# A change to a kernel

A Trainium2 kernel in raw Bass. Each change is traced through the code before it is run; then its result is given, and at the end why.

## The inputs

The reference program's inputs, by name, type and shape:

~~~text
r_dense_features: float32 [2048, 128]
ids: int32 [2048, 26]
tbl_0: float32 [125000, 128]
tbl_1: float32 [12500, 128]
tbl_2: float32 [1000, 128]
tbl_3: float32 [1250, 128]
tbl_4: float32 [1000, 128]
tbl_5: float32 [1000, 128]
tbl_6: float32 [1000, 128]
tbl_7: float32 [12500, 128]
tbl_8: float32 [1250, 128]
tbl_9: float32 [12500, 128]
tbl_10: float32 [1000, 128]
tbl_11: float32 [12500, 128]
tbl_12: float32 [1250, 128]
tbl_13: float32 [1250, 128]
tbl_14: float32 [12500, 128]
tbl_15: float32 [1250, 128]
tbl_16: float32 [1250, 128]
tbl_17: float32 [1250, 128]
tbl_18: float32 [1250, 128]
tbl_19: float32 [12500, 128]
tbl_20: float32 [12500, 128]
tbl_21: float32 [12500, 128]
tbl_22: float32 [1250, 128]
tbl_23: float32 [1000, 128]
tbl_24: float32 [1000, 128]
tbl_25: float32 [1000, 128]
W_top1: float32 [607, 512]
b_top1: float32 [512]
W_top2: float32 [512, 256]
b_top2: float32 [256]
W_top3: float32 [256, 1]
~~~

## The kernel

This version passes the check below.

~~~python
import concourse.bass as bass
from concourse import mybir
from contextlib import ExitStack
BATCH = 2048
P = 128
NUM_TABLES = 26
F = NUM_TABLES + 1
FM = F - 1
PAIRS = F * FM // 2
LOOKED_UP = (4, 5, 6, 10, 23, 24)
GATHERED = tuple(f for f in range(NUM_TABLES) if f not in LOOKED_UP)
ORDER = (0,) + tuple(1 + f for f in GATHERED + LOOKED_UP)
X = len(LOOKED_UP)
NG = len(GATHERED)
ROWS = 1000
KT = 8
KP = ROWS // KT
B = 32
TILES = 4
GROUPS = BATCH // (P * TILES)
ALL_TILES = GROUPS * TILES
GS = P * TILES
QUADS = P // 4
DUO_SAMPLES = 2 * P
CHUNKS = ((0, 1, 2), (3, 4, 5))
HALF = 2
TB = 4
NB = -(-NG // TB)
BATCH_SIZES = tuple(min(TB, NG - b * TB) for b in range(NB))
QB = 4
GB = QUADS // QB
ZC = [(c, min(P, PAIRS - c)) for c in range(0, PAIRS, P)]
PAIR_AT = [sum(FM - k for k in range(i)) for i in range(F)]
H1, H2 = 512, 256
H1C, H2C = H1 // P, H2 // P
USE_DENSE = H1C
USE_L2 = USE_DENSE + 1
USE_L3 = USE_L2 + H2C
USES = USE_L3 + 1
assert USES % 2 == 0 and NB % 2 == 1 and sum(len(c) for c in CHUNKS) == X
def counts(value):
    return not isinstance(value, int) or value > 0
def dlrm_kernel(nc, dense, ids_tiles, ids_rows, gathered_tables, looked_up_tables, w1, b1, w2, b2, w3,
                identity_c, row_numbers_c, out):
    f32 = mybir.dt.float32
    f32r = mybir.dt.float32r
    i32 = mybir.dt.int32
    ALU = mybir.AluOpType
    RELU = mybir.ActivationFunctionType.Relu
    ctx = ExitStack()
    with ctx:
        def sb(name, shape, dt=f32):
            return ctx.enter_context(nc.sbuf_tensor(name, shape, dt))
        def bank(name):
            return ctx.enter_context(nc.psum_tensor(name, [P, 512], f32))
        def sem(name):
            return ctx.enter_context(nc.semaphore(name))
        identity = sb("identity", [P, P])
        row_numbers = sb("row_numbers", [KP, KT])
        indices = sb("indices", [P, TILES, NUM_TABLES], i32)
        ids = [sb(f"ids{h}", [P, HALF, DUO_SAMPLES], i32) for h in range(2)]
        rows = sb("rows", [P, 2, NG, P])
        dense_rows = sb("dense_rows", [P, 2, P])
        table_hi = sb("table_hi", [KP, X, KT * P], f32r)
        table_lo = sb("table_lo", [KP, X, KT * P], f32r)
        onehot = sb("onehot", [KP, 2, KT, DUO_SAMPLES], f32r)
        rows_t = sb("rows_t", [P, TILES, QUADS, 4, B])
        dots = sb("dots", [P, QUADS, FM])
        turned = sb("turned", [P, FM, B])
        pairs = sb("pairs", [P, PAIRS])
        pairs_t = sb("pairs_t", [P, len(ZC), GS])
        dense_t = sb("dense_t", [P, GS])
        h1_t = sb("h1_t", [P, H1C, GS])
        h2_t = sb("h2_t", [P, H2C, GS])
        w1_sb = sb("w1_sb", [P, 1 + len(ZC), H1])
        w2_sb = sb("w2_sb", [P, H1C, H2])
        w3_sb = sb("w3_sb", [P, H2C])
        b1_sb = sb("b1_sb", [P, H1C])
        b2_sb = sb("b2_sb", [P, H2C])
        y_sb = sb("y_sb", [P, ALL_TILES])
        w1_dense2 = pairs_t[:, 2, :]
        staged = [h1_t[0:KP, 0:2, :].rearrange("p c n -> p (c n)"),
                  h1_t[0:KP, 2:4, :].rearrange("p c n -> p (c n)"),
                  pairs_t[0:KP, 0:2, :].rearrange("p c n -> p (c n)")]
        STAGED = len(staged)
        transpose_banks = [bank(f"transpose_bank{i}") for i in range(2)]
        lookup_banks = [bank(f"lookup_bank{i}") for i in range(2)]
        dots_banks = [bank(f"dots_bank{i}") for i in range(2)]
        layer_banks = [bank(f"layer_bank{i}") for i in range(2)]
        identity_loaded = sem("identity_loaded")
        numbers_loaded = sem("numbers_loaded")
        weights_loaded = sem("weights_loaded")
        table_staged = [sem(f"table_staged{s}") for s in range(STAGED)]
        hi_made = sem("hi_made")
        lo_made = sem("lo_made")
        memory_cleared = sem("memory_cleared")
        dense_weights_summed = sem("dense_weights_summed")
        indices_loaded = [sem(f"indices_loaded{t}") for t in range(TILES)]
        ids_loaded = [sem(f"ids_loaded{h}") for h in range(2)]
        dense_loaded = sem("dense_loaded")
        gathers_begun = sem("gathers_begun")
        gathered = [[sem(f"gathered{s}_{b}") for b in range(NB)] for s in range(2)]
        onehot_made = sem("onehot_made")
        looked_up = sem("looked_up")
        lookup_stored = sem("lookup_stored")
        transposed = sem("transposed")
        transposed_stored = sem("transposed_stored")
        dense_stored = sem("dense_stored")
        dots_done = sem("dots_done")
        dots_stored_act = sem("dots_stored_act")
        dots_stored_dve = sem("dots_stored_dve")
        dots_turned = sem("dots_turned")
        pairs_packed = sem("pairs_packed")
        pairs_transposed = sem("pairs_transposed")
        pairs_t_stored = sem("pairs_t_stored")
        layer_done = sem("layer_done")
        layer_stored = sem("layer_stored")
        out_stored = sem("out_stored")
        def looked_up_before(g, t, k=0):
            return (g * 2 + t // 2) * X + (len(CHUNKS[0]) if t % 2 else 0) + k
        def lookup_slot(t, k):
            return looked_up_before(0, t, k) % 2
        def uses_before(g, t):
            return 2 + (g * 2 + t // 2) * USES
        SHIFTS = (-1, -2, USES - 2, USES - 3)
        def after(g, t):
            return (g, t + 1) if t + 1 < TILES else (g + 1, 0)
        BESIDE = ((2, 3), (4,), (), ())
        LAST = (GROUPS - 1, TILES - 1)
        block = ctx.enter_context(nc.Block())
        @block.sync
        def _(sp):
            def load_indices(g, t):
                tile = g * TILES + t
                if counts(tile - 3):
                    sp.wait_ge(transposed, (tile - 3) * NB)
                sp.dma_start(indices[:, t, :], ids_tiles[bass.ds(tile, 1), :, :].rearrange("a p f -> p (a f)")
                             ).then_inc(indices_loaded[t], 16)
            def load_dense(g, t):
                duo = g * 2 + t // 2
                if counts(duo):
                    sp.wait_ge(dense_stored, duo)
                sp.dma_start(dense_rows[:],
                             dense[bass.ds(duo * DUO_SAMPLES, DUO_SAMPLES), :].rearrange("(t p) d -> p t d", p=P)
                             ).then_inc(dense_loaded, 16)
            def load_ids(g, t, h):
                tables = CHUNKS[t % 2][h * HALF:(h + 1) * HALF]
                before = looked_up_before(g, t)
                made = before if h else before - len(CHUNKS[(t + 1) % 2]) + HALF
                if counts(made):
                    sp.wait_ge(onehot_made, made)
                sp.dma_start(ids[h][:, 0:len(tables), :],
                             ids_rows[tables[0]:tables[-1] + 1,
                                      bass.ds(g * GS + (t // 2) * DUO_SAMPLES, DUO_SAMPLES)]
                             .partition_broadcast(P)).then_inc(ids_loaded[h], 16)
            def load_tile(g, t):
                load_indices(g, t)
                load_ids(g, t, 0)
                load_ids(g, t, 1)
            def stage_table(x):
                s = x % STAGED
                if x >= STAGED:
                    sp.wait_ge(lo_made, x - STAGED + 1)
                full = KP // 16 * 16
                src = looked_up_tables[x].rearrange("(p k) d -> p (k d)", k=KT)
                sp.dma_start(staged[s][0:full, :], src[0:full, :]).then_inc(table_staged[s], 16)
                sp.dma_start(staged[s][full:KP, :], src[full:KP, :]).then_inc(table_staged[s], 16)
            load_indices(0, 0)
            stage_table(0)
            load_ids(0, 0, 0)
            sp.dma_start(row_numbers[:], row_numbers_c).then_inc(numbers_loaded, 16)
            stage_table(1)
            sp.dma_start(identity[:], identity_c).then_inc(identity_loaded, 16)
            load_dense(0, 0)
            stage_table(2)
            load_ids(0, 0, 1)
            stage_table(3)
            stage_table(4)
            load_indices(0, 1)
            stage_table(5)
            load_ids(0, 1, 0)
            sp.dma_start(w1_sb[:, 0, :], w1[0:P, :]).then_inc(weights_loaded, 16)
            sp.dma_start(w1_dense2, w1[P:2 * P, :]).then_inc(weights_loaded, 16)
            for c, (at, n) in enumerate(ZC):
                sp.dma_start(w1_sb[0:n, 1 + c, :], w1[2 * P + at:2 * P + at + n, :]).then_inc(weights_loaded, 16)
            sp.dma_start(w2_sb[:], w2.rearrange("(c p) n -> p c n", p=P)).then_inc(weights_loaded, 16)
            sp.dma_start(w3_sb[:], w3).then_inc(weights_loaded, 16)
            sp.dma_start(b1_sb[:], b1).then_inc(weights_loaded, 16)
            sp.dma_start(b2_sb[:], b2).then_inc(weights_loaded, 16)
            load_indices(0, 2)
            load_ids(0, 1, 1)
            load_ids(0, 2, 0)
            load_ids(0, 2, 1)
            load_dense(0, 2)
            load_tile(0, 3)
            with sp.Fori(1, GROUPS) as g:
                for t in range(TILES):
                    load_tile(g, t)
                    if t % 2 == 0:
                        load_dense(g, t)
        WEIGHT_LOADS = 2 + len(ZC) + 4
        @block.gpsimd
        def _(pool):
            def gather_tile(g, t):
                tile = g * TILES + t
                pool.wait_ge(indices_loaded[t], (g + 1) * 16)
                if counts(tile - 1):
                    pool.wait_ge(transposed, (tile - 1) * NB)
                pool.sem_inc(gathers_begun, 1)
                for n, f in enumerate(GATHERED):
                    nc.gpsimd.indirect_dma_start(
                        rows[:, t % 2, n, :], None, gathered_tables[n],
                        bass.IndirectOffsetOnAxis(indices[:, t, f:f + 1], 0)
                    ).then_inc(gathered[t % 2][n // TB], 16)
            for t in range(TILES):
                gather_tile(0, t)
            with pool.Fori(1, GROUPS) as g:
                for t in range(TILES):
                    gather_tile(g, t)
        @block.tensor
        def _(pe):
            def transpose_pairs(g, t, stored, bank=0):
                tile = g * TILES + t
                pe.wait_ge(pairs_packed, tile + 1)
                pe.wait_ge(transposed_stored, stored)
                for c, (at, n) in enumerate(ZC):
                    last = nc.tensor.transpose(transpose_banks[bank][0:n, c * P:(c + 1) * P],
                                               pairs[:, at:at + n], identity[:])
                last.then_inc(pairs_transposed, 1)
            def transpose_features(g, t, b):
                tile = g * TILES + t
                if b == 0:
                    if counts(tile):
                        pe.wait_ge(transposed_stored, tile * NB)
                elif b == 1:
                    if counts(tile - 1):
                        pe.wait_ge(pairs_t_stored, tile - 1)
                else:
                    pe.wait_ge(transposed_stored, tile * NB + b - 1)
                pe.wait_ge(gathered[t % 2][b], (g * 2 + t // 2 + 1) * 16 * BATCH_SIZES[b])
                into = transpose_banks[(b + 1) % 2]
                for i in range(BATCH_SIZES[b]):
                    last = nc.tensor.transpose(into[:, i * P:(i + 1) * P], rows[:, t % 2, b * TB + i, :],
                                               identity[:])
                last.then_inc(transposed, 1)
            def transpose_dense(duo, bank):
                pe.wait_ge(dense_loaded, (duo + 1) * 16)
                for t in range(2):
                    last = nc.tensor.transpose(layer_banks[bank][:, t * P:(t + 1) * P], dense_rows[:, t, :],
                                               identity[:])
                last.then_inc(layer_done, 1)
            def look_up(g, t, k):
                x = CHUNKS[t % 2][k]
                before = looked_up_before(g, t, k)
                pe.wait_ge(onehot_made, before + 1)
                if counts(before - 1):
                    pe.wait_ge(lookup_stored, before - 1)
                s = lookup_slot(t, k)
                if isinstance(before, int) and before < X:
                    pe.wait_ge(lo_made, x + 1)
                for n in range(KT):
                    for half in (table_hi, table_lo):
                        last = nc.tensor.matmul(lookup_banks[s][:, 0:DUO_SAMPLES],
                                                half[:, x, n * P:(n + 1) * P], onehot[:, s, n, :],
                                                start=(n == 0 and half is table_hi),
                                                stop=(n == KT - 1 and half is table_lo))
                last.then_inc(looked_up, 1)
            def dot_products(g, t):
                tile = g * TILES + t
                pe.wait_ge(transposed_stored, (tile + 1) * NB)
                pe.wait_ge(dense_stored, g * 2 + t // 2 + 1)
                pe.wait_ge(lookup_stored, (g * 2 + t // 2 + 1) * X)
                for i in range(GB):
                    if counts(tile * GB + i - 1):
                        pe.wait_ge(dots_stored_act, tile * GB + i - 1)
                        pe.wait_ge(dots_stored_dve, tile * GB + i - 1)
                    for b in range(QB):
                        quad = rows_t[:, t, i * QB + b, :, :]
                        last = nc.tensor.matmul(dots_banks[i % 2][0:3 * B + FM, b * 4 * FM:(b + 1) * 4 * FM],
                                                quad.rearrange("p j f -> p (j f)")[:, 1:1 + 3 * B + FM],
                                                quad[:, :, 0:FM], start=True, stop=True)
                    last.then_inc(dots_done, 1)
            def step(g, t, layer_3_of=None):
                transpose_features(g, t, 0)
                transpose_features(g, t, 1)
                for k in range(len(CHUNKS[(t + 1) % 2])):
                    look_up(*after(g, t), k)
                    for b in BESIDE[k]:
                        transpose_features(g, t, b)
                    if k == 0 and layer_3_of is not None:
                        layer_3(*layer_3_of)
            def layer_1(g, t, outputs, n=DUO_SAMPLES, shift=0):
                before = uses_before(g, t)
                at = t * P
                for m in outputs:
                    pe.wait_ge(layer_stored, before + shift + m - 1)
                    into = layer_banks[(shift + m) % 2][:, 0:n]
                    nc.tensor.matmul(into, w1_sb[:, 0, m * P:(m + 1) * P], dense_t[:, at:at + n],
                                     start=True, stop=False)
                    for c, (_, k) in enumerate(ZC):
                        last = nc.tensor.matmul(into, w1_sb[0:k, 1 + c, m * P:(m + 1) * P],
                                                pairs_t[0:k, c, at:at + n], start=False,
                                                stop=(c == len(ZC) - 1))
                    last.then_inc(layer_done, 1)
            def layer_2(g, t, n=DUO_SAMPLES, shift=0):
                pe.wait_ge(layer_stored, uses_before(g, t) + shift + USE_L2)
                at = t * P
                for m in range(H2C):
                    into = layer_banks[(shift + USE_L2 + m) % 2][:, 0:n]
                    for c in range(H1C):
                        last = nc.tensor.matmul(into, w2_sb[:, c, m * P:(m + 1) * P], h1_t[:, c, at:at + n],
                                                start=(c == 0), stop=(c == H1C - 1))
                    last.then_inc(layer_done, 1)
            def layer_3(g, t, n=DUO_SAMPLES, shift=0):
                pe.wait_ge(layer_stored, uses_before(g, t) + shift + USE_L3)
                at = t * P
                into = layer_banks[(shift + USE_L3) % 2]
                for a in range(n // P):
                    for c in range(H2C):
                        last = nc.tensor.matmul(into[:, a:a + 1], h2_t[:, c, at + a * P:at + (a + 1) * P],
                                                w3_sb[:, c:c + 1], start=(c == 0), stop=(c == H2C - 1))
                last.then_inc(layer_done, 1)
            def finish_layer_1(g, t):
                layer_1(g, t, (H1C - 1,))
                pe.wait_ge(layer_stored, uses_before(g, t) + USE_DENSE - 1)
                transpose_dense(g * 2 + t // 2 + 2, USE_DENSE % 2)
            for k in range(len(CHUNKS[0])):
                look_up(0, 0, k)
            pe.wait_ge(identity_loaded, 16)
            transpose_dense(0, 0)
            step(0, 0)
            pe.wait_ge(memory_cleared, 2)
            dot_products(0, 0)
            step(0, 1)
            transpose_pairs(0, 0, 2 * NB - 1)
            dot_products(0, 1)
            transpose_dense(1, 1)
            step(0, 2)
            pe.wait_ge(weights_loaded, WEIGHT_LOADS * 16)
            pe.wait_ge(dense_weights_summed, 1)
            with pe.Fori(0, GROUPS - 1) as g:
                T = g * TILES
                transpose_pairs(g, 1, (T + 3) * NB - 1)
                dot_products(g, 2)
                pe.wait_ge(pairs_t_stored, T + 2)
                layer_1(g, 0, range(H1C - 1))
                step(g, 3)
                finish_layer_1(g, 0)
                transpose_pairs(g, 2, (T + 4) * NB - 1)
                dot_products(g, 3)
                layer_2(g, 0)
                step(g + 1, 0, layer_3_of=(g, 0))
                transpose_pairs(g, 3, (T + 5) * NB - 1)
                dot_products(g + 1, 0)
                pe.wait_ge(pairs_t_stored, T + 4)
                layer_1(g, 2, range(H1C - 1))
                step(g + 1, 1)
                finish_layer_1(g, 2)
                transpose_pairs(g + 1, 0, (T + 6) * NB - 1)
                dot_products(g + 1, 1)
                layer_2(g, 2)
                step(g + 1, 2, layer_3_of=(g, 2))
            g, t = LAST
            batches_before = (ALL_TILES - 1) * NB
            transpose_pairs(g, 1, batches_before - 1)
            dot_products(g, 2)
            transpose_features(g, t, 0)
            transpose_features(g, t, 1)
            pe.wait_ge(pairs_t_stored, ALL_TILES - 2)
            layer_1(g, 0, range(H1C))
            transpose_features(g, t, 2)
            layer_2(g, 0, shift=SHIFTS[0])
            transpose_features(g, t, 3)
            layer_3(g, 0, shift=SHIFTS[0])
            transpose_pairs(g, 2, batches_before + NB - 2, bank=1)
            pe.wait_ge(pairs_t_stored, ALL_TILES - 1)
            transpose_features(g, t, NB - 1)
            dot_products(g, t)
            layer_1(g, 2, range(H1C), n=P, shift=SHIFTS[0])
            layer_2(g, 2, n=P, shift=SHIFTS[1])
            layer_3(g, 2, n=P, shift=SHIFTS[1])
            transpose_pairs(g, t, ALL_TILES * NB)
            pe.wait_ge(pairs_t_stored, ALL_TILES)
            layer_1(g, t, range(H1C), n=P, shift=SHIFTS[2])
            layer_2(g, t, n=P, shift=SHIFTS[3])
            layer_3(g, t, n=P, shift=SHIFTS[3])
        ACT_BLOCKS = ((0, 1, 2), (0, 1))
        DVE_BLOCKS = ((3,), (2, 3))
        def dots_block(i, j):
            return dots_banks[i % 2][B * j:B * j + FM, 0:QB * 4 * FM].rearrange(
                "p (b j f) -> p b j f", j=4, f=FM)[:, :, j, :]
        @block.scalar
        def _(act):
            def store_look_up(g, t, k):
                s = lookup_slot(t, k)
                act.wait_ge(looked_up, looked_up_before(g, t, k) + 1)
                pair = rows_t[:, t - t % 2:t - t % 2 + 2, :, :, 1 + NG + CHUNKS[t % 2][k]]
                nc.scalar.copy(pair.rearrange("p a q j -> p a j q"),
                               lookup_banks[s][:, 0:DUO_SAMPLES].rearrange("p (a j q) -> p a j q", a=2, j=4)
                               ).then_inc(lookup_stored, 1)
            def store_features(g, t, b):
                into = transpose_banks[(b + 1) % 2]
                act.wait_ge(transposed, (g * TILES + t) * NB + b + 1)
                at, n = 1 + b * TB, BATCH_SIZES[b]
                nc.scalar.copy(rows_t[:, t, :, :, at:at + n].rearrange("p q j f -> p f j q"),
                               into[:, 0:n * P].rearrange("p (f j q) -> p f j q", f=n, j=4)
                               ).then_inc(transposed_stored, 1)
            def store_dense(t, use, bank):
                act.wait_ge(layer_done, use + 1)
                src = layer_banks[bank][:, 0:DUO_SAMPLES]
                nc.scalar.copy(rows_t[:, t:t + 2, :, :, 0].rearrange("p t q j -> p t j q"),
                               src.rearrange("p (t j q) -> p t j q", t=2, j=4)).then_inc(dense_stored, 1)
                nc.scalar.copy(dense_t[:, t * P:t * P + DUO_SAMPLES], src).then_inc(layer_stored, 1)
            def step(g, t, layer_3_of=None):
                store_features(g, t, 0)
                store_features(g, t, 1)
                for k in range(len(CHUNKS[(t + 1) % 2])):
                    store_look_up(*after(g, t), k)
                    for b in BESIDE[k]:
                        store_features(g, t, b)
                    if k == 0 and layer_3_of is not None:
                        store_layer_3(*layer_3_of)
            def store_dots(g, t):
                tile = g * TILES + t
                if counts(tile):
                    act.wait_ge(dots_turned, tile)
                for i in range(GB):
                    act.wait_ge(dots_done, tile * GB + i + 1)
                    for j in ACT_BLOCKS[i % 2]:
                        last = nc.scalar.copy(dots[B * j:B * j + FM, i * QB:(i + 1) * QB, :], dots_block(i, j))
                    last.then_inc(dots_stored_act, 1)
            def store_layer_1(g, t, outputs, n=DUO_SAMPLES, shift=0):
                before = uses_before(g, t)
                at = t * P
                for m in outputs:
                    act.wait_ge(layer_done, before + shift + m + 1)
                    nc.scalar.activation(h1_t[:, m, at:at + n], layer_banks[(shift + m) % 2][:, 0:n], RELU,
                                         bias=b1_sb[:, m:m + 1]).then_inc(layer_stored, 1)
            def store_layer_2(g, t, n=DUO_SAMPLES, shift=0):
                before = uses_before(g, t)
                at = t * P
                for m in range(H2C):
                    act.wait_ge(layer_done, before + shift + USE_L2 + m + 1)
                    nc.scalar.activation(h2_t[:, m, at:at + n], layer_banks[(shift + USE_L2 + m) % 2][:, 0:n],
                                         RELU, bias=b2_sb[:, m:m + 1]).then_inc(layer_stored, 1)
            def store_layer_3(g, t, n=DUO_SAMPLES, shift=0):
                act.wait_ge(layer_done, uses_before(g, t) + shift + USE_L3 + 1)
                tiles = n // P
                nc.scalar.copy(y_sb[:, bass.ds(g * TILES + t, tiles)],
                               layer_banks[(shift + USE_L3) % 2][:, 0:tiles]).then_inc(layer_stored, 1)
            def finish_layer_1(g, t):
                store_layer_1(g, t, (H1C - 1,))
                store_dense(t, uses_before(g, t) + USE_DENSE, USE_DENSE % 2)
            for x in range(X):
                act.wait_ge(table_staged[x % STAGED], (x // STAGED + 1) * 32)
                nc.scalar.copy(table_hi[:, x, :], staged[x % STAGED]).then_inc(hi_made, 1)
                if x >= 3:
                    store_look_up(0, 0, x - 3)
            store_dense(0, use=0, bank=0)
            step(0, 0)
            act.wait_ge(memory_cleared, 2)
            store_dots(0, 0)
            step(0, 1)
            store_dots(0, 1)
            store_dense(2, use=1, bank=1)
            step(0, 2)
            act.wait_ge(weights_loaded, WEIGHT_LOADS * 16)
            with act.Fori(0, GROUPS - 1) as g:
                store_dots(g, 2)
                store_layer_1(g, 0, range(H1C - 1))
                step(g, 3)
                finish_layer_1(g, 0)
                store_dots(g, 3)
                store_layer_2(g, 0)
                step(g + 1, 0, layer_3_of=(g, 0))
                store_dots(g + 1, 0)
                store_layer_1(g, 2, range(H1C - 1))
                step(g + 1, 1)
                finish_layer_1(g, 2)
                store_dots(g + 1, 1)
                store_layer_2(g, 2)
                step(g + 1, 2, layer_3_of=(g, 2))
            g, t = LAST
            store_dots(g, 2)
            store_features(g, t, 0)
            store_features(g, t, 1)
            store_layer_1(g, 0, range(H1C))
            store_features(g, t, 2)
            store_layer_2(g, 0, shift=SHIFTS[0])
            store_features(g, t, 3)
            store_layer_3(g, 0, shift=SHIFTS[0])
            store_features(g, t, NB - 1)
            store_dots(g, t)
            store_layer_1(g, 2, range(H1C), n=P, shift=SHIFTS[0])
            store_layer_2(g, 2, n=P, shift=SHIFTS[1])
            store_layer_3(g, 2, n=P, shift=SHIFTS[1])
            store_layer_1(g, t, range(H1C), n=P, shift=SHIFTS[2])
            store_layer_2(g, t, n=P, shift=SHIFTS[3])
            store_layer_3(g, t, n=P, shift=SHIFTS[3])
            act.wait_ge(layer_stored, uses_before(g, t) + SHIFTS[3] + USE_L3 + 1)
            act.dma_start(out, y_sb[:]).then_inc(out_stored, 16)
            act.wait_ge(out_stored, 16)
        @block.vector
        def _(dve):
            def start_onehot(g, t, k):
                h = k // HALF
                before = looked_up_before(g, t, k)
                dve.wait_ge(ids_loaded[h], (g * TILES + t + 1) * 16)
                if counts(before - 1):
                    dve.wait_ge(looked_up, before - 1)
            def make_onehot(t, k, n):
                return nc.vector.tensor_scalar(onehot[:, lookup_slot(t, k), n, :],
                                               ids[k // HALF][0:KP, k % HALF, :],
                                               row_numbers[:, n:n + 1], None, ALU.is_equal)
            def whole_onehot(g, t, k):
                start_onehot(g, t, k)
                for n in range(KT):
                    last = make_onehot(t, k, n)
                last.then_inc(onehot_made, 1)
            def store_dots(g, t, i):
                tile = g * TILES + t
                dve.wait_ge(dots_done, tile * GB + i + 1)
                for j in DVE_BLOCKS[i % 2]:
                    last = nc.vector.tensor_copy(dots[B * j:B * j + FM, i * QB:(i + 1) * QB, :], dots_block(i, j))
                last.then_inc(dots_stored_dve, 1)
            def turn_dots(g, t):
                tile = g * TILES + t
                dve.wait_ge(dots_stored_act, (tile + 1) * GB)
                dve.wait_ge(dots_stored_dve, (tile + 1) * GB)
                nc.vector.transpose(turned[:, :, :], dots[:, :, :].rearrange("p q i -> p i q")
                                    ).then_inc(dots_turned, 1)
            def pack_pairs(g, t, features):
                tile = g * TILES + t
                if features[0] == 0:
                    dve.wait_ge(dots_turned, tile + 1)
                    if counts(tile):
                        dve.wait_ge(pairs_transposed, tile)
                for i in features:
                    last = nc.vector.tensor_copy(pairs[:, PAIR_AT[i]:PAIR_AT[i + 1]], turned[:, i, i:FM])
                if features[-1] == FM - 1:
                    last.then_inc(pairs_packed, 1)
            def store_pairs_t(g, t, bank=0):
                tile = g * TILES + t
                dve.wait_ge(pairs_transposed, tile + 1)
                for c in range(0, len(ZC), 2):
                    n = ZC[c][1]
                    cs = min(2, len(ZC) - c)
                    last = nc.vector.tensor_copy(
                        pairs_t[0:n, c:c + cs, t * P:(t + 1) * P],
                        transpose_banks[bank][0:n, c * P:(c + cs) * P].rearrange("p (c s) -> p c s", c=cs))
                last.then_inc(pairs_t_stored, 1)
            def step(g, t, dots_of, look_ups=True):
                ahead = after(g, t)
                parts = iter([(k, n) for k in range(2) for n in range(KT)] if look_ups else ())
                def some_onehots(count):
                    for _, (k, n) in zip(range(count), parts):
                        if n == 0:
                            start_onehot(*ahead, k)
                        last = make_onehot(ahead[1], k, n)
                        if n == KT - 1:
                            last.then_inc(onehot_made, 1)
                some_onehots(4)
                for i in range(GB):
                    store_dots(*dots_of, i)
                    some_onehots(2 - i % 2)
                turn_dots(*dots_of)
                pack_pairs(*dots_of, range(FM // 2))
                if look_ups:
                    for k in range(2, len(CHUNKS[(t + 1) % 2])):
                        whole_onehot(*ahead, k)
                pack_pairs(*dots_of, range(FM // 2, FM))
            nc.vector.memset(dots[:], 0.0).then_inc(memory_cleared, 1)
            nc.vector.memset(rows_t[:, :, :, :, F:B], 0.0).then_inc(memory_cleared, 1)
            dve.wait_ge(numbers_loaded, 16)
            def make_lo(x):
                dve.wait_ge(table_staged[x % STAGED], (x // STAGED + 1) * 32)
                dve.wait_ge(hi_made, x + 1)
                nc.vector.tensor_tensor(table_lo[:, x, :], staged[x % STAGED], table_hi[:, x, :].bitcast(f32),
                                        ALU.subtract).then_inc(lo_made, 1)
            for t, chunk in enumerate(CHUNKS):
                for k, x in enumerate(chunk):
                    make_lo(x)
                    whole_onehot(0, t, k)
            dve.wait_ge(weights_loaded, WEIGHT_LOADS * 16)
            nc.vector.tensor_tensor(w1_sb[:, 0, :], w1_sb[:, 0, :], w1_dense2, ALU.add
                                    ).then_inc(dense_weights_summed, 1)
            step(0, 1, (0, 0))
            store_pairs_t(0, 0)
            step(0, 2, (0, 1))
            with dve.Fori(0, GROUPS - 1) as g:
                store_pairs_t(g, 1)
                step(g, 3, (g, 2))
                store_pairs_t(g, 2)
                step(g + 1, 0, (g, 3))
                store_pairs_t(g, 3)
                step(g + 1, 1, (g + 1, 0))
                store_pairs_t(g + 1, 0)
                step(g + 1, 2, (g + 1, 1))
            g, t = LAST
            store_pairs_t(g, 1)
            step(g, t, (g, 2), look_ups=False)
            store_pairs_t(g, 2, bank=1)
            for i in range(GB):
                store_dots(g, t, i)
            turn_dots(g, t)
            pack_pairs(g, t, range(FM))
            store_pairs_t(g, t)
def kernel(**inputs):
    import numpy as np
    import concourse.bacc as bacc
    from concourse.bass_utils import run_bass_kernel_spmd
    def pair_row(i, j):
        a, b = sorted((ORDER[i], ORDER[j]))
        return P + a * (F - 1) - a * (a - 1) // 2 + b - a - 1
    w1_rows = list(range(P)) + list(range(P + PAIRS, P + PAIRS + P))
    w1_rows += [pair_row(i, j) for i in range(F) for j in range(i + 1, F)]
    ids = np.asarray(inputs["ids"])
    arrays = {
        "dense": np.asarray(inputs["r_dense_features"]),
        "ids_tiles": ids.reshape(BATCH // P, P, NUM_TABLES),
        "ids_rows": ids.T[list(LOOKED_UP)],
        "w1": np.asarray(inputs["W_top1"])[w1_rows],
        "b1": np.asarray(inputs["b_top1"]).reshape(H1C, P).T,
        "w2": np.asarray(inputs["W_top2"]),
        "b2": np.asarray(inputs["b_top2"]).reshape(H2C, P).T,
        "w3": np.asarray(inputs["W_top3"]).reshape(H2C, P).T,
        "identity": np.eye(P, dtype=np.float32),
        "row_numbers": np.arange(ROWS, dtype=np.float32).reshape(KP, KT),
    }
    for f in range(NUM_TABLES):
        arrays[f"tbl_{f}"] = np.asarray(inputs[f"tbl_{f}"])
    arrays = {f"in_{k}": np.ascontiguousarray(a) for k, a in arrays.items()}
    nc = bacc.Bacc("TRN2", target_bir_lowering=False, num_devices=1)
    ap = {k[3:]: nc.dram_tensor(k, a.shape, mybir.dt.from_np(a.dtype), kind="ExternalInput").ap()
          for k, a in arrays.items()}
    out = nc.dram_tensor("out", [P, ALL_TILES], mybir.dt.float32, kind="ExternalOutput").ap()
    dlrm_kernel(nc, ap["dense"], ap["ids_tiles"], ap["ids_rows"], [ap[f"tbl_{f}"] for f in GATHERED],
                [ap[f"tbl_{f}"] for f in LOOKED_UP], ap["w1"], ap["b1"], ap["w2"], ap["b2"], ap["w3"],
                ap["identity"], ap["row_numbers"], out)
    result = run_bass_kernel_spmd(nc, [arrays], core_ids=[0])
    return result.results[0]["out"].T.reshape(BATCH, 1)
~~~

## The check

Each version is built for the chip and then run in the instruction-level simulator with its race detector on. The run must end, and the outputs must be finite and agree with the reference within bounds. A version can fail by a data race, a semaphore race, a deadlock, NaN or inf, wrong values, a read of memory that it has not written, or a refusal by the build. The simulator fills memory that was never written with NaN and refuses most reads of bytes that still belong to an earlier tile.

## Change 1, to the kernel above

~~~diff
--- before.py
+++ after.py
@@ -7,7 +7,7 @@
 F = NUM_TABLES + 1
 FM = F - 1
 PAIRS = F * FM // 2
-LOOKED_UP = (4, 5, 6, 10, 23, 24)
+LOOKED_UP = (2, 4, 5, 6, 10, 23, 24)
 GATHERED = tuple(f for f in range(NUM_TABLES) if f not in LOOKED_UP)
 ORDER = (0,) + tuple(1 + f for f in GATHERED + LOOKED_UP)
 X = len(LOOKED_UP)
@@ -22,7 +22,7 @@
 GS = P * TILES
 QUADS = P // 4
 DUO_SAMPLES = 2 * P
-CHUNKS = ((0, 1, 2), (3, 4, 5))
+CHUNKS = ((0, 1, 2, 3), (4, 5, 6))
 HALF = 2
 TB = 4
 NB = -(-NG // TB)
@@ -122,7 +122,7 @@
             return looked_up_before(0, t, k) % 2
         def uses_before(g, t):
             return 2 + (g * 2 + t // 2) * USES
-        SHIFTS = (-1, -2, USES - 2, USES - 3)
+        SHIFTS = (-1, USES - 2)
         def after(g, t):
             return (g, t + 1) if t + 1 < TILES else (g + 1, 0)
         BESIDE = ((2, 3), (4,), (), ())
@@ -227,7 +227,7 @@
                     last = nc.tensor.transpose(transpose_banks[bank][0:n, c * P:(c + 1) * P],
                                                pairs[:, at:at + n], identity[:])
                 last.then_inc(pairs_transposed, 1)
-            def transpose_features(g, t, b):
+            def transpose_features(g, t, b, bank=None):
                 tile = g * TILES + t
                 if b == 0:
                     if counts(tile):
@@ -236,9 +236,9 @@
                     if counts(tile - 1):
                         pe.wait_ge(pairs_t_stored, tile - 1)
                 else:
-                    pe.wait_ge(transposed_stored, tile * NB + b - 1)
+                    pe.wait_ge(transposed_stored, tile * NB + b - (bank is None))
                 pe.wait_ge(gathered[t % 2][b], (g * 2 + t // 2 + 1) * 16 * BATCH_SIZES[b])
-                into = transpose_banks[(b + 1) % 2]
+                into = transpose_banks[(b + 1) % 2 if bank is None else bank]
                 for i in range(BATCH_SIZES[b]):
                     last = nc.tensor.transpose(into[:, i * P:(i + 1) * P], rows[:, t % 2, b * TB + i, :],
                                                identity[:])
@@ -280,15 +280,13 @@
                                                 quad.rearrange("p j f -> p (j f)")[:, 1:1 + 3 * B + FM],
                                                 quad[:, :, 0:FM], start=True, stop=True)
                     last.then_inc(dots_done, 1)
-            def step(g, t, layer_3_of=None):
+            def step(g, t):
                 transpose_features(g, t, 0)
                 transpose_features(g, t, 1)
                 for k in range(len(CHUNKS[(t + 1) % 2])):
                     look_up(*after(g, t), k)
                     for b in BESIDE[k]:
                         transpose_features(g, t, b)
-                    if k == 0 and layer_3_of is not None:
-                        layer_3(*layer_3_of)
             def layer_1(g, t, outputs, n=DUO_SAMPLES, shift=0):
                 before = uses_before(g, t)
                 at = t * P
@@ -302,26 +300,28 @@
                                                 pairs_t[0:k, c, at:at + n], start=False,
                                                 stop=(c == len(ZC) - 1))
                     last.then_inc(layer_done, 1)
-            def layer_2(g, t, n=DUO_SAMPLES, shift=0):
-                pe.wait_ge(layer_stored, uses_before(g, t) + shift + USE_L2)
+            def layer_2(g, t, n=DUO_SAMPLES, shift=0, dense=True):
+                before, first = uses_before(g, t), shift + USE_L2 - (not dense)
                 at = t * P
+                pe.wait_ge(layer_stored, before + shift + H1C)
                 for m in range(H2C):
-                    into = layer_banks[(shift + USE_L2 + m) % 2][:, 0:n]
+                    pe.wait_ge(layer_stored, before + first + m - 1)
+                    into = layer_banks[(first + m) % 2][:, 0:n]
                     for c in range(H1C):
                         last = nc.tensor.matmul(into, w2_sb[:, c, m * P:(m + 1) * P], h1_t[:, c, at:at + n],
                                                 start=(c == 0), stop=(c == H1C - 1))
                     last.then_inc(layer_done, 1)
-            def layer_3(g, t, n=DUO_SAMPLES, shift=0):
-                pe.wait_ge(layer_stored, uses_before(g, t) + shift + USE_L3)
+            def layer_3(g, t, n=DUO_SAMPLES, shift=0, dense=True):
+                use = shift + USE_L3 - (not dense)
+                pe.wait_ge(layer_stored, uses_before(g, t) + use)
                 at = t * P
-                into = layer_banks[(shift + USE_L3) % 2]
                 for a in range(n // P):
                     for c in range(H2C):
-                        last = nc.tensor.matmul(into[:, a:a + 1], h2_t[:, c, at + a * P:at + (a + 1) * P],
+                        last = nc.tensor.matmul(layer_banks[use % 2][:, a:a + 1],
+                                                h2_t[:, c, at + a * P:at + (a + 1) * P],
                                                 w3_sb[:, c:c + 1], start=(c == 0), stop=(c == H2C - 1))
                 last.then_inc(layer_done, 1)
-            def finish_layer_1(g, t):
-                layer_1(g, t, (H1C - 1,))
+            def next_dense(g, t):
                 pe.wait_ge(layer_stored, uses_before(g, t) + USE_DENSE - 1)
                 transpose_dense(g * 2 + t // 2 + 2, USE_DENSE % 2)
             for k in range(len(CHUNKS[0])):
@@ -345,21 +345,25 @@
                 pe.wait_ge(pairs_t_stored, T + 2)
                 layer_1(g, 0, range(H1C - 1))
                 step(g, 3)
-                finish_layer_1(g, 0)
+                layer_1(g, 0, (H1C - 1,))
                 transpose_pairs(g, 2, (T + 4) * NB - 1)
                 dot_products(g, 3)
+                next_dense(g, 0)
                 layer_2(g, 0)
-                step(g + 1, 0, layer_3_of=(g, 0))
+                step(g + 1, 0)
+                layer_3(g, 0)
                 transpose_pairs(g, 3, (T + 5) * NB - 1)
                 dot_products(g + 1, 0)
                 pe.wait_ge(pairs_t_stored, T + 4)
                 layer_1(g, 2, range(H1C - 1))
                 step(g + 1, 1)
-                finish_layer_1(g, 2)
+                layer_1(g, 2, (H1C - 1,))
                 transpose_pairs(g + 1, 0, (T + 6) * NB - 1)
                 dot_products(g + 1, 1)
+                next_dense(g, 2)
                 layer_2(g, 2)
-                step(g + 1, 2, layer_3_of=(g, 2))
+                step(g + 1, 2)
+                layer_3(g, 2)
             g, t = LAST
             batches_before = (ALL_TILES - 1) * NB
             transpose_pairs(g, 1, batches_before - 1)
@@ -369,21 +373,22 @@
             pe.wait_ge(pairs_t_stored, ALL_TILES - 2)
             layer_1(g, 0, range(H1C))
             transpose_features(g, t, 2)
-            layer_2(g, 0, shift=SHIFTS[0])
+            layer_2(g, 0, dense=False)
             transpose_features(g, t, 3)
-            layer_3(g, 0, shift=SHIFTS[0])
+            layer_3(g, 0, dense=False)
             transpose_pairs(g, 2, batches_before + NB - 2, bank=1)
+            transpose_features(g, t, NB - 1, bank=0)
             pe.wait_ge(pairs_t_stored, ALL_TILES - 1)
-            transpose_features(g, t, NB - 1)
+            layer_1(g, 2, (0, 1), n=P, shift=SHIFTS[0])
             dot_products(g, t)
-            layer_1(g, 2, range(H1C), n=P, shift=SHIFTS[0])
-            layer_2(g, 2, n=P, shift=SHIFTS[1])
-            layer_3(g, 2, n=P, shift=SHIFTS[1])
-            transpose_pairs(g, t, ALL_TILES * NB)
+            layer_1(g, 2, (2, 3), n=P, shift=SHIFTS[0])
+            layer_2(g, 2, n=P, shift=SHIFTS[0], dense=False)
+            layer_3(g, 2, n=P, shift=SHIFTS[0], dense=False)
+            transpose_pairs(g, t, ALL_TILES * NB, bank=1)
             pe.wait_ge(pairs_t_stored, ALL_TILES)
-            layer_1(g, t, range(H1C), n=P, shift=SHIFTS[2])
-            layer_2(g, t, n=P, shift=SHIFTS[3])
-            layer_3(g, t, n=P, shift=SHIFTS[3])
+            layer_1(g, t, range(H1C), n=P, shift=SHIFTS[1])
+            layer_2(g, t, n=P, shift=SHIFTS[1], dense=False)
+            layer_3(g, t, n=P, shift=SHIFTS[1], dense=False)
         ACT_BLOCKS = ((0, 1, 2), (0, 1))
         DVE_BLOCKS = ((3,), (2, 3))
         def dots_block(i, j):
@@ -398,8 +403,8 @@
                 nc.scalar.copy(pair.rearrange("p a q j -> p a j q"),
                                lookup_banks[s][:, 0:DUO_SAMPLES].rearrange("p (a j q) -> p a j q", a=2, j=4)
                                ).then_inc(lookup_stored, 1)
-            def store_features(g, t, b):
-                into = transpose_banks[(b + 1) % 2]
+            def store_features(g, t, b, bank=None):
+                into = transpose_banks[(b + 1) % 2 if bank is None else bank]
                 act.wait_ge(transposed, (g * TILES + t) * NB + b + 1)
                 at, n = 1 + b * TB, BATCH_SIZES[b]
                 nc.scalar.copy(rows_t[:, t, :, :, at:at + n].rearrange("p q j f -> p f j q"),
@@ -411,15 +416,13 @@
                 nc.scalar.copy(rows_t[:, t:t + 2, :, :, 0].rearrange("p t q j -> p t j q"),
                                src.rearrange("p (t j q) -> p t j q", t=2, j=4)).then_inc(dense_stored, 1)
                 nc.scalar.copy(dense_t[:, t * P:t * P + DUO_SAMPLES], src).then_inc(layer_stored, 1)
-            def step(g, t, layer_3_of=None):
+            def step(g, t):
                 store_features(g, t, 0)
                 store_features(g, t, 1)
                 for k in range(len(CHUNKS[(t + 1) % 2])):
                     store_look_up(*after(g, t), k)
                     for b in BESIDE[k]:
                         store_features(g, t, b)
-                    if k == 0 and layer_3_of is not None:
-                        store_layer_3(*layer_3_of)
             def store_dots(g, t):
                 tile = g * TILES + t
                 if counts(tile):
@@ -436,20 +439,19 @@
                     act.wait_ge(layer_done, before + shift + m + 1)
                     nc.scalar.activation(h1_t[:, m, at:at + n], layer_banks[(shift + m) % 2][:, 0:n], RELU,
                                          bias=b1_sb[:, m:m + 1]).then_inc(layer_stored, 1)
-            def store_layer_2(g, t, n=DUO_SAMPLES, shift=0):
-                before = uses_before(g, t)
+            def store_layer_2(g, t, n=DUO_SAMPLES, shift=0, dense=True):
+                before, first = uses_before(g, t), shift + USE_L2 - (not dense)
                 at = t * P
                 for m in range(H2C):
-                    act.wait_ge(layer_done, before + shift + USE_L2 + m + 1)
-                    nc.scalar.activation(h2_t[:, m, at:at + n], layer_banks[(shift + USE_L2 + m) % 2][:, 0:n],
+                    act.wait_ge(layer_done, before + first + m + 1)
+                    nc.scalar.activation(h2_t[:, m, at:at + n], layer_banks[(first + m) % 2][:, 0:n],
                                          RELU, bias=b2_sb[:, m:m + 1]).then_inc(layer_stored, 1)
-            def store_layer_3(g, t, n=DUO_SAMPLES, shift=0):
-                act.wait_ge(layer_done, uses_before(g, t) + shift + USE_L3 + 1)
-                tiles = n // P
-                nc.scalar.copy(y_sb[:, bass.ds(g * TILES + t, tiles)],
-                               layer_banks[(shift + USE_L3) % 2][:, 0:tiles]).then_inc(layer_stored, 1)
-            def finish_layer_1(g, t):
-                store_layer_1(g, t, (H1C - 1,))
+            def store_layer_3(g, t, n=DUO_SAMPLES, shift=0, dense=True):
+                use, tiles = shift + USE_L3 - (not dense), n // P
+                act.wait_ge(layer_done, uses_before(g, t) + use + 1)
+                nc.scalar.copy(y_sb[:, bass.ds(g * TILES + t, tiles)], layer_banks[use % 2][:, 0:tiles]
+                               ).then_inc(layer_stored, 1)
+            def store_next_dense(g, t):
                 store_dense(t, uses_before(g, t) + USE_DENSE, USE_DENSE % 2)
             for x in range(X):
                 act.wait_ge(table_staged[x % STAGED], (x // STAGED + 1) * 32)
@@ -469,35 +471,40 @@
                 store_dots(g, 2)
                 store_layer_1(g, 0, range(H1C - 1))
                 step(g, 3)
-                finish_layer_1(g, 0)
+                store_layer_1(g, 0, (H1C - 1,))
                 store_dots(g, 3)
+                store_next_dense(g, 0)
                 store_layer_2(g, 0)
-                step(g + 1, 0, layer_3_of=(g, 0))
+                step(g + 1, 0)
+                store_layer_3(g, 0)
                 store_dots(g + 1, 0)
                 store_layer_1(g, 2, range(H1C - 1))
                 step(g + 1, 1)
-                finish_layer_1(g, 2)
+                store_layer_1(g, 2, (H1C - 1,))
                 store_dots(g + 1, 1)
+                store_next_dense(g, 2)
                 store_layer_2(g, 2)
-                step(g + 1, 2, layer_3_of=(g, 2))
+                step(g + 1, 2)
+                store_layer_3(g, 2)
             g, t = LAST
             store_dots(g, 2)
             store_features(g, t, 0)
             store_features(g, t, 1)
             store_layer_1(g, 0, range(H1C))
             store_features(g, t, 2)
-            store_layer_2(g, 0, shift=SHIFTS[0])
+            store_layer_2(g, 0, dense=False)
             store_features(g, t, 3)
-            store_layer_3(g, 0, shift=SHIFTS[0])
-            store_features(g, t, NB - 1)
+            store_layer_3(g, 0, dense=False)
+            store_features(g, t, NB - 1, bank=0)
+            store_layer_1(g, 2, (0, 1), n=P, shift=SHIFTS[0])
             store_dots(g, t)
-            store_layer_1(g, 2, range(H1C), n=P, shift=SHIFTS[0])
-            store_layer_2(g, 2, n=P, shift=SHIFTS[1])
-            store_layer_3(g, 2, n=P, shift=SHIFTS[1])
-            store_layer_1(g, t, range(H1C), n=P, shift=SHIFTS[2])
-            store_layer_2(g, t, n=P, shift=SHIFTS[3])
-            store_layer_3(g, t, n=P, shift=SHIFTS[3])
-            act.wait_ge(layer_stored, uses_before(g, t) + SHIFTS[3] + USE_L3 + 1)
+            store_layer_1(g, 2, (2, 3), n=P, shift=SHIFTS[0])
+            store_layer_2(g, 2, n=P, shift=SHIFTS[0], dense=False)
+            store_layer_3(g, 2, n=P, shift=SHIFTS[0], dense=False)
+            store_layer_1(g, t, range(H1C), n=P, shift=SHIFTS[1])
+            store_layer_2(g, t, n=P, shift=SHIFTS[1], dense=False)
+            store_layer_3(g, t, n=P, shift=SHIFTS[1], dense=False)
+            act.wait_ge(layer_stored, uses_before(g, t) + SHIFTS[1] + USE_L3)
             act.dma_start(out, y_sb[:]).then_inc(out_stored, 16)
             act.wait_ge(out_stored, 16)
         @block.vector
@@ -604,7 +611,7 @@
                 store_dots(g, t, i)
             turn_dots(g, t)
             pack_pairs(g, t, range(FM))
-            store_pairs_t(g, t)
+            store_pairs_t(g, t, bank=1)
 def kernel(**inputs):
     import numpy as np
     import concourse.bacc as bacc
~~~

### Trace

1. The diff, hunk by hunk.
 - `LOOKED_UP` gains table 2. `X` becomes 7, `NG` 19, `NB` stays 5, and the gather batch sizes become 4,4,4,4,3.
 - `CHUNKS` becomes `((0,1,2,3),(4,5,6))`.
 - `SHIFTS` becomes `(-1, 6)`, since `USES` is 8.
 - PE `transpose_features` takes a `bank`, and its wait depends on it.
 - PE `step` loses `layer_3_of`. `layer_2` and `layer_3` take `dense`, and `layer_2` waits per output.
 - `finish_layer_1` becomes `next_dense`, issued after `dot_products`. `layer_3` follows the whole step.
 - The tail of PE reorders layers, uses transpose bank 0 for the last batch and bank 1 for the last pairs.
 - ACT mirrors each of these (`store_features`, `store_layer_2`, `store_layer_3`, `store_next_dense`, tail, final wait).
 - DVE: only the last `store_pairs_t(g, t, bank=1)`.
 - The SP and Pool blocks are untouched by any hunk.

2. Constants and shapes. The assertion asks `USES % 2 == 0` (8), `NB % 2 == 1` (5) and `sum(len(c) for c in CHUNKS) == X` (4+3=7); it holds. The tensors sized by `X` are `table_hi` and `table_lo`, [125, 7, 1024], 28672 bytes per partition each. `rows` shrinks to 19456 bytes.

3. SBUF space. Growth is 2*4096 less 1024, so 7168 bytes. The whole sum: identity through `ids` 5056, `rows` and `dense_rows` 20480, tables 57344, `onehot` 16384, `rows_t` 65536, `dots`, `turned` and `pairs` 8060, `pairs_t` and `dense_t` 8192, `h1_t` and `h2_t` 12288, `w1_sb` and `w2_sb` 12288, small ones 96. That is 205724 bytes. The Trainium skill gives about 208 KiB usable, so about 7,100 bytes are left and it fits.

4. Does an odd `X` break the one-hot slots? `lookup_slot(t, k)` is taken at g=0, while the real position adds 14*g, an even number. For t=2, k=0 the position is 7, slot 1; the previous lookup, t=1, k=2, is position 6, slot 0. Slots alternate in every group.

5. Do the id buffers cope with a chunk of four? Tile 0 loads tables (0,1) into `ids[0]` and (2,3) into `ids[1]`; tile 1 loads (4,5) and (6). The h=0 wait, `before - len(CHUNKS[(t + 1) % 2]) + HALF`, is 4-4+2=2 for tile 1, i.e. both users of `ids[0]` are made. For h=1 it is 4, all of tile 0. These sizes follow the new chunks.

6. The startup of the looked-up tables. Each table passes through `staged[x % STAGED]`, with `STAGED` 3. ACT runs
 `for x in range(X): act.wait_ge(table_staged[x % STAGED], (x // STAGED + 1) * 32)`.
 By hand: x=0,1,2 wait for 32 on semaphores 0,1,2; x=3,4,5 wait for 64 on 0,1,2; x=6 waits for 96 on `table_staged[0]`.
 After x=3,4,5 ACT issues `store_look_up(0, 0, x - 3)` for k=0,1,2; x=6 would bring k=3, matching the four-lookup chunk in the PE loop `for k in range(len(CHUNKS[0]))`.

7. Who raises `table_staged[0]` to 96? The only increments are in `stage_table`, two DMAs of +16 each per call, 32 together. SP calls it literally: `stage_table(0)`, `stage_table(1)`, `stage_table(2)`, `stage_table(3)`, `stage_table(4)`, `stage_table(5)`. There is no loop over `X` and no call with 6; the `Fori` only runs `load_tile` and `load_dense`. Semaphore 0 gets x=0 and x=3: 64 in all. ACT's wait for 96 is never met.

8. Could anything else let the program go on? DVE reaches `make_lo(6)` at t=1, k=2 and also waits `table_staged[0]` at 96, so `lo_made` stops at 6. ACT is stopped before its own copy for x=6, so `hi_made` stops at 6 and `store_look_up(0, 0, 3)` and `store_dense(0, ...)` never issue.

9. PE up to that point. The four `look_up(0, 0, k)`: k=3 needs `onehot_made` 4, `lookup_stored` 2 and `lo_made` 4, all reached (ACT stores k=1 at x=4). Then `transpose_dense(0, 0)`, `transpose_features(0, 0, 0)` and `(0, 0, 1)` carry no store wait for tile 0. `look_up(0, 1, 0)` has before=4, needs `lookup_stored` 3 and `lo_made` 5; both are met. `transpose_features(0, 0, 2)` then waits `transposed_stored` at 1, which ACT never gives. PE stops too. Nothing in SP is waiting to stage table 6 later, so no schedule escapes.

10. Can a race be met before the stop? The lookup banks: k=2 reuses slot 0 and waits `lookup_stored` 1; k=3 reuses slot 1 and waits 2; `look_up(0,1,0)` waits 3. One-hot slot reuse waits `looked_up` at `before - 1`. Reusing `staged[0]` at x=3 waits `lo_made` 1, which itself follows `hi_made` 1, so both readers are finished. `w1_dense2` lies in chunk 2 of `pairs_t`, apart from `staged[2]` on chunks 0 and 1. No pair of accesses in this stretch is left unordered.

11. The rest, briefly. Steady layer uses per duo are outputs 0-3, dense 4, layer 2 at 5 and 6, layer 3 at 7; PE and ACT issue them in the same order after the move. `dot_products(g, 3)` needs `dense_stored` 2g+2, which the previous dense already gave, so moving `next_dense` behind it makes no cycle.

12. The tail uses. At g=3, duo t=0 starts at 50: layer 1 at 50-53, layer 2 at 54-55, layer 3 at 56. Duo t=2 starts at 58 with shift -1: 57-60, 61-62, 63. Tile 3 with shift 6: 64-67, 68-69, 70. The final wait is 58+6+7=71, the exact count.

13. The tail banks. Pairs of tile 2 go into bank 1 after batch 2 is stored (`batches_before + NB - 2`). The last batch goes into bank 0 with the wait `tile * NB + 4`, so batch 3 is stored. The last pairs go into bank 1, after `pairs_t_stored` `ALL_TILES - 1`, and DVE reads bank 1. These agree.

14. Weighing. The relayered schedule and the tail hold as traced, and space suffices. The added seventh table is consumed by ACT and DVE, but SP stages only six. The wait for 96 on a semaphore that stops at 64 comes in the prologue on every schedule, ahead of any loop. The forecast is a deadlock, with ACT at x=6, DVE at `make_lo(6)` and PE behind them.

Verdict before the run: it deadlocks (chance of passing: 2 in 100).

### Result

The version deadlocked.

~~~text
DeadlockException: Deadlock detected!
simulate(): machine quiescent with 17 timeline(s) still parked — deadlock:
  core 0 I-2398: parked on SemWait { wait: SyncWait { sync_type: semaphore, id: 103, ant_name: Some("table_staged0"), wait_mode: sem_ge_imm, wait_value: Some(96), wait_reg: None }, receive_overhead_ns: 8 }
  core 0 I-3154: parked on SemWait { wait: SyncWait { sync_type: semaphore, id: 103, ant_name: Some("table_staged0"), wait_mode: sem_ge_imm, wait_value: Some(96), wait_reg: None }, receive_overhead_ns: 11 }
  core 0 I-358: parked on SemWait { wait: SyncWait { sync_type: semaphore, id: 131, ant_name: Some("transposed"), wait_mode: sem_ge_imm, wait_value: Some(5), wait_reg: None }, receive_overhead_ns: 8 }
  core 0 I-853: parked on SemWait { wait: SyncWait { sync_type: semaphore, id: 132, ant_name: Some("transposed_stored"), wait_mode: sem_ge_imm, wait_value: Some(1), wait_reg: None }, receive_overhead_ns: 12 }
[cut]
~~~

## Trying a fix

Steps 7 to 9 found it: I-2398 and I-3154 await 96 on `table_staged0`; I-853 is PE at `transposed_stored` 1, and I-358 likely Pool at `transposed` 5. The message is cut. SP must supply `stage_table(6)`, in the prologue, since ACT and DVE need it there.

~~~diff
--- before.py
+++ after.py
@@ -180,4 +180,5 @@
             stage_table(5)
             load_ids(0, 1, 0)
+            stage_table(6)
             sp.dma_start(w1_sb[:, 0, :], w1[0:P, :]).then_inc(weights_loaded, 16)
             sp.dma_start(w1_dense2, w1[P:2 * P, :]).then_inc(weights_loaded, 16)
~~~

The call's two DMAs raise `table_staged[0]` from 64 to 96. Its own wait, `lo_made` 4, follows both earlier readers of `staged[0]` and needs nothing issued later by SP, so it adds no cycle. Layer 1 reuses `h1_t` only after `look_up(0, 1, 2)` has seen `lo_made` 7. No tensor grows. The remaining risk is a fault in the steady loop or the tail that the stop hid; steps 11 to 13 hold on a recount. Chance of passing: 90 in 100.

The patched version passed the check.

The pass confirms that staging table 6 lets the prologue finish and that the loop and tail, reached for the first time, also hold; it was not run on a chip. The patch cures the fault, since the seventh table's data arrives along with the increments. It gives up no part of the change. The calls stay literal, so an eighth entry in `LOOKED_UP` would need another call by hand.

## Why change 1 failed

The deciding rule comes from the code: an increment that is never issued cannot meet a wait. Before the change `X` was 6, so the six literal calls supplied exactly what the loops of ACT and DVE consumed.

A chip would hang too (not run); the Trainium skill's page on debugging hangs lists unsatisfiable semaphore waits as a cause.

The trace in hindsight. The forecast was right. Steps 6 and 7 decided it, and step 9 also named in advance where PE would stop.

The SBUF sum of 205724 bytes, the one-hot slots, the tail uses ending at 70 with a final wait of 71, and the tail transpose banks all recount the same. The stop hid the steady state and the tail; the patched version keeps those lines, so its pass settles the doubts of steps 11 to 13 for the simulator. No step rested on left-out lines or a guess.

To carry over. When a change lengthens a list whose size drives loops on some engines, check every place on the other engines where the same items are issued by hand, and compare the total of increments with the largest wait.
